# A change to a kernel

A Trainium2 kernel in raw Bass. Each change is traced through the code before it is run; then its result is given, and at the end why.

## The inputs

From the reference program:

~~~python
kernel_name = 'mk_macaron_d2_jaxref_r8_82a42d'
~~~

The reference program's inputs, by name, type and shape:

~~~text
L0_attn_x: float32 [8, 1024, 128]
L0_attn_Wq: float32 [128, 128]
L0_attn_Wk: float32 [128, 128]
L0_attn_Wv: float32 [128, 128]
L0_attn_Wo: float32 [128, 128]
L0_ffn_router_w: float32 [8, 128]
L0_ffn_lora_down: float32 [8, 16, 128]
L0_ffn_lora_up: float32 [8, 128, 16]
L1_attn_W_DQ: float32 [128, 32]
L1_attn_b_DQ: float32 [32]
L1_attn_W_UQ: float32 [32, 1024]
L1_attn_b_UQ: float32 [1024]
L1_attn_W_DKV: float32 [128, 32]
L1_attn_b_DKV: float32 [32]
L1_attn_W_UK: float32 [32, 1024]
L1_attn_b_UK: float32 [1024]
L1_attn_W_UV: float32 [32, 1024]
L1_attn_b_UV: float32 [1024]
L1_attn_W_QR: float32 [32, 256]
L1_attn_b_QR: float32 [256]
L1_attn_W_KR: float32 [128, 32]
L1_attn_b_KR: float32 [32]
L1_attn_W_O: float32 [1024, 128]
L1_attn_b_O: float32 [128]
L1_ffn_weight: float32 [128, 128]
L1_ffn_bias: float32 [128]
~~~

## The kernel

This version passes the check below. Parts that the changes do not touch are left out, as marked.

~~~python
import itertools
from contextlib import ExitStack
import numpy as np
import concourse.bass as bass
from concourse import mybir
F32 = mybir.dt.float32
F32R = mybir.dt.float32r
BF16 = mybir.dt.bfloat16
F8 = mybir.dt.float8e4
I32 = mybir.dt.int32
ALU = mybir.AluOpType
ACT = mybir.ActivationFunctionType
AX_X = mybir.AxisListType.X
P = 128
B, T, C = 8, 1024, 128
NT = T // P
HALF = T // 2
LN_EPS = 1e-5
E, R = 8, 16
W = 64
H0, D0 = 16, 8
NB = T // W
HB = NB // 2
REP = 4
# ... lines 25 to 31 stand in the diff
NQ = C // QB
FP6_UNIT = 2.0 ** 6
NH, DK, DC, DR = 8, 128, 32, 32
KR = DC + DR
QR = 3 * DC
QUARTER = T // 4
SCALE1 = 1.0 / float(np.sqrt(DK + DR))
class Count:
    def __init__(self, sem):
        self.sem, self.n, self.value = sem, 0, {}
    def up(self, key):
        self.n += 1
        self.value[key] = self.n
        return self.sem, 1
    def at(self, key):
        return self.sem, self.value.get(key, 1)
# ... lines 48 to 53 left out
class Engine:
    def __init__(self, engine):
        self.engine, self.seen = engine, {}
    def wait_ge(self, sem, value):
        if self.seen.get(sem.name, 0) < value:
            self.seen[sem.name] = value
            self.engine.wait_ge(sem, value)
# ... lines 61 to 73 left out
        self.tensor_reduce, self.scalar_tensor_tensor = engine.tensor_reduce, engine.scalar_tensor_tensor
        self.bn_stats, self.bn_aggr = engine.bn_stats, engine.bn_aggr
class GpSimdE(Engine):
    def __init__(self, engine):
        super().__init__(engine)
        self.tensor_copy, self.memset = engine.tensor_copy, engine.memset
        self.tensor_tensor, self.tensor_scalar = engine.tensor_tensor, engine.tensor_scalar
STAGES = "awbcmd"
def last_norm(stage, b):
    if b >= 2:
# ... lines 84 to 139 stand in the diff
Q_BUFS, P_BUFS = 3, 8
def low_rank_plan():
    U = B * NH
    PARTS = {"query": 3, "shift": 2, "o": 2, "turn": 2, "cq": 3, "key": 3, "const": 2, "value": 2,
             "back": 2, "proj": 2}
    had, banks = {}, itertools.cycle((6, 7))
    def begin(item):
        j = next(banks)
        before = had.get(j)
        had[j] = item
        return [item, j, before, 1]
    def prepare(b):
        return ([(kind, b, i) for kind in ("turn", "cq", "key") for i in range(2)]
                + [("const", b, 0), ("value", b, 0)])
    def regular(g):
        for kind, i, at in (("query", 0, -15), ("query", 1, -11), ("shift", 0, -6), ("shift", 1, -2), ("o", 0, 15)):
            u, rest = divmod(g - at, NT)
# ... lines 157 to 161 left out
    opening = []
    for item in [("bias", 0, 0)] + prepare(0):
        if item[0] == "bias":
            opening.append(((item, None, None), 1))
            continue
        run = begin(item)
        for part in range(1, PARTS[item[0]] + 1):
            opening.append((tuple(run[:3]), part))
    steps, running, waiting = [], [], []
    g = -PIPELINE
    while g < NT * U + 10 or running or waiting:
        early, late = [], []
        b, r = divmod(g, NT * NH)
        if 0 <= b < B - 1:
            if r < 8:
                early.append(((("norm", b + 1, r + 1), None, None), 1))
            elif r == 8:
                early.append(((("bias", b + 1, 0), None, None), 1))
                waiting += prepare(b + 1)
        if r == (9 if b < B else 7) and 1 <= b <= B:
            waiting += [("back", b - 1, i) for i in range(4)] + [("proj", b - 1, i) for i in range(2)]
        for run in running:
# ... lines 184 to 186 left out
        item = regular(g)
        if item is None and waiting and (g % NT in (0, 3, 4) or g >= NT * U):
            item = waiting.pop(0)
        if item:
            run = begin(item)
# ... lines 192 to 196 left out
def build_program(nc, x_in, w128, w_mla, w64, w33, w1, consts, spread_in, out):
    ctx = ExitStack()
    with ctx:
        def sb(name, shape, dt, where=ctx):
            return where.enter_context(nc.sbuf_tensor(name, shape, dt))
# ... lines 202 to 204 left out
        def signal(name):
            counts.append(Count(new_sem(name)))
            return counts[-1]
        pair = [ctx.enter_context(nc.psum_tensor(f"pair{i}", [P, 1024], F32)) for i in range(4)]
        def bank(j):
            return pair[j // 2][:, (j % 2) * 512:(j % 2) * 512 + 512]
        x = sb("x", [P, B * NT, C], F32)
        yT = sb("yT", [P, B, PADT], F32)
# ... lines 213 to 230 left out
        up_gated = sb("up_gated", [P, 2, C], F32)
        w_mix = sb("w_mix", [P, B, C], F32)
# ... lines 233 to 235 left out
        eye = cst[:, 0:P]
        mask_any, mask_first = cst[:, P:2 * P], cst[:, 2 * P:3 * P]
        o = 3 * P
        slots = cst[:, o:o + 1], cst[:, o + 1:o + 2]
# ... lines 240 to 242 left out
        at = [0]
        def cut(n, src=Wt, rows=P):
# ... lines 245 to 248 left out
        lora_down = cut(C)
        lora_up = cut(C)
        w_qk = cut(P), cut(P)
        wv = cut(P)
        w_dq = cut(QR)
        w_keys = cut(P)
        b_keys = cut(1)
        w_ffn = cut(C)
        b_dq = Wt[0:QR, at[0]:at[0] + 1]
        wo0 = Wt64[:, :].rearrange("p (a n) -> p a n", a=2)
        w_qr = Wt33[:, :].rearrange("p (h i) -> p h i", h=NH)
        b_ffn, b_o, b_dkv = Wt1[:, 0:C], Wt1[:, C:2 * C], Wt1[:, 2 * C:2 * C + DC]
        win = ExitStack()
        queries = sb("queries", [P, 2, QUADS, HB, 2, W], F32R, win)
        keys = sb("keys", [P, 2, QUADS, PADT], F32R, win)
# ... lines 264 to 278 stand in the diff
        w_uq = cut(NH * (QR + 2), Wm).rearrange("p (h i) -> p h i", h=NH)
        w_uk = cut(NH * (DC + 1), Wm).rearrange("p (h i) -> p h i", h=NH)
        w_uv = cut(NH * (DC + 1), Wm).rearrange("p (h i) -> p h i", h=NH)
        w_o = cut(NH * C, Wm).rearrange("p (h i) -> p h i", h=NH)
        nb = NT * NQ
        def quantised_tiles(label):
            with ExitStack() as own:
                tq = sb(f"{label}_tq", [P, 2, nb, QB], F32, own)
                q8 = sb(f"{label}_q8", [P, 2, nb, QB], F8, own)
                scale, rscale = (sb(f"{label}_{n}", [P, 2, nb], F32, own) for n in ("scale", "rscale"))
                xd = sb(f"{label}_xd", [P, 2, nb, QB], F32, own)
                xdT = sb(f"{label}_xdT", [P, 2, T], F32, own)
                return tq, q8, scale, rscale, xd, xdT
# ... lines 292 to 299 left out
        w_out = sb("w_out", [P, 2, C], F32, low)
        bo_row = sb("bo_row", [1, C], F32, low)
        bo_all = sb("bo_all", [P, C], F32, low)
# ... lines 303 to 325 left out
        S_BANKS, T_BANK, O_BANK = (0, 1, 2, 3), 4, 5
# ... lines 327 to 336 left out
        x_dve, x_pool = signal("x_updated_by_dve"), signal("x_updated_by_pool")
        turned, featured = signal("features_turned"), signal("features_copied")
# ... lines 339 to 343 left out
        def y_ready(stage, b):
            return (y_act if stage in "cd" and b >= 2 or stage == "m" and b else y_dve).at((stage, b))
        def norm_stats(e, stage, b, first, last):
            k = b % 2
            if first == 0:
                e.wait_ge(*x_updated(stage, b))
                if last_norm(stage, b):
                    e.wait_ge(*y_ready(*last_norm(stage, b)))
            for t in range(first, last):
                ins = e.bn_stats(stats[:, k, t, :], x[:, b * NT + t, :])
            if last == NT:
                ins.then_inc(*stats_done.up((stage, b)))
# ... lines 356 to 371 left out
        def norm_scale(e, stage, b, first, last):
            k = b % 2
            if first == 0:
                e.wait_ge(*rstd_done.at((stage, b)))
                if y_free(stage, b):
                    e.wait_ge(*y_free(stage, b))
            for t in range(first, last):
                ins = e.tensor_scalar(y[:, k, t, :], x[:, b * NT + t, :], mv[:, k, t, 0:1],
                                      rstd[:, k, t:t + 1], ALU.subtract, ALU.mult)
            if last == NT:
                ins.then_inc(*y_dve.up((stage, b)))
        def norm_pool(e, stage, b, offset=False):
            k = b % 2
            e.wait_ge(*mv_done.at((stage, b)))
            e.tensor_scalar(veps[:, k, :], mv[:, k, :, 1], LN_EPS, None, ALU.add).then_inc(*mean_done.up((stage, b, 0)))
            e.wait_ge(*mean_done.at((stage, b, 0)))
            e.tensor_tensor(rstd[:, k, :], veps[:, k, :], halfneg[:, :], ALU.pow).then_inc(*rstd_done.up((stage, b)))
            if offset:
                e.tensor_scalar(mean_neg[:, k, :], mv[:, k, :, 0], -1.0, None, ALU.mult).then_inc(
                    *mean_done.up((stage, b, 1)))
                e.wait_ge(*mean_done.at((stage, b, 1)))
                e.wait_ge(*rstd_done.at((stage, b)))
                e.tensor_tensor(mean_neg[:, k, :], mean_neg[:, k, :], rstd[:, k, :], ALU.mult).then_inc(
                    *mean_done.up((stage, b, 2)))
        def norm_scale_act(e, stage, b, first, last):
# ... lines 397 to 400 left out
            for t in range(first, last):
                ins = e.activation(y[:, k, t, :], x[:, b * NT + t, :], ACT.Identity, bias=mean_neg[:, k, t:t + 1],
                                   scale=rstd[:, k, t:t + 1])
# ... lines 404 to 408 left out
        def pe_gated(e, L):
            if L == "b":
                e.wait_ge(*exps.at(2 * B * NB - 1))
                e.wait_ge(*x_dve.at(("w", B - 1)))
            else:
                e.wait_ge(*const_landed)
            for b in range(B):
                e.wait_ge(*y_ready(L, b))
                for half in range(2):
                    j = 2 * (b % 2) + half
                    if b >= 2:
                        e.wait_ge(*featured.at((L, b - 2, half)))
                    for t in range(NT // 2):
                        ins = e.transpose(bank(j)[:, t * P:(t + 1) * P], y[:, b % 2, half * (NT // 2) + t, :], eye)
                    ins.then_inc(*turned.up((L, b, half)))
            e.wait_ge(*weights_landed)
            e.wait_ge(*featured.at((L, B - 1, 1)))
# ... lines 426 to 436 left out
            for b in range(B):
                for half in range(2):
                    j = 6 + half
                    if b:
                        e.wait_ge(*x_dve.at((L, b - 1, half)))
# ... lines 442 to 446 left out
        def act_gated(e, L):
            for b in range(B):
                for half in range(2):
                    j = 2 * (b % 2) + half
                    e.wait_ge(*turned.at((L, b, half)))
                    e.activation(yT[:, b, W + half * HALF:W + (half + 1) * HALF], bank(j), ACT.Copy).then_inc(
                        *featured.up((L, b, half)))
            e.wait_ge(*gate_steps.at((L, "d")))
            e.activation(gate_buf[:, 10, 3:4], gate_buf[:, 10, 2:3], ACT.Exp).then_inc(*exp_done.up(L))
# ... lines 456 to 460 left out
        def dve_gated(e, L, n_early):
# ... lines 462 to 476 left out
            e.tensor_reduce(top[:, 0:1], logit, AX_X, ALU.max).then_inc(*gate_steps.up((L, "top")))
            e.wait_ge(*gate_steps.at((L, "top")))
            e.scalar_tensor_tensor(out=eq1, in0=logit, scalar=top[:, 0:1], in1=expert_rank,
                                   op0=ALU.is_equal, op1=ALU.mult).then_inc(*gate_steps.up((L, "eq1")))
            e.wait_ge(*gate_steps.at((L, "eq1")))
            e.tensor_reduce(wm1, eq1, AX_X, ALU.max).then_inc(*gate_steps.up((L, "wm1")))
# ... lines 483 to 485 left out
            e.scalar_tensor_tensor(out=rest, in0=sel1, scalar=-3.0e38, in1=logit, op0=ALU.mult,
                                   op1=ALU.add).then_inc(*gate_steps.up((L, "rest")))
            e.wait_ge(*gate_steps.at((L, "rest")))
            e.tensor_reduce(top2[:, 0:1], rest, AX_X, ALU.max).then_inc(*gate_steps.up((L, "top2")))
            e.wait_ge(*gate_steps.at((L, "top2")))
            e.tensor_tensor(d_, top2[:, 0:1], top[:, 0:1], ALU.subtract).then_inc(*gate_steps.up((L, "d")))
            e.scalar_tensor_tensor(out=eq2, in0=rest, scalar=top2[:, 0:1], in1=expert_rank,
                                   op0=ALU.is_equal, op1=ALU.mult).then_inc(*gate_steps.up((L, "eq2")))
            e.wait_ge(*gate_steps.at((L, "eq2")))
            e.tensor_reduce(wm2, eq2, AX_X, ALU.max).then_inc(*gate_steps.up((L, "wm2")))
# ... lines 496 to 498 left out
            e.tensor_scalar(den, e_, 1.0, None, ALU.add).then_inc(*gate_steps.up((L, "den")))
# ... lines 500 to 502 left out
            e.tensor_tensor(g2, g1, e_, ALU.mult).then_inc(*gate_steps.up((L, "g2")))
            e.tensor_scalar(ga, sel1, g1, None, ALU.mult).then_inc(*gate_steps.up((L, "ga")))
            e.wait_ge(*gate_steps.at((L, "ga")))
            e.scalar_tensor_tensor(out=gb, in0=sel2, scalar=g2, in1=ga, op0=ALU.mult,
                                   op1=ALU.add).then_inc(*gate_steps.up((L, "gb")))
# ... lines 508 to 513 left out
            for b in range(B):
                if b >= 2:
                    e.wait_ge(*mixed.at((L, b - 2)))
                e.tensor_scalar(up_gated[:, b % 2, :], lora_up, gate_col[:, b:b + 1], None,
                                ALU.mult).then_inc(*up_done.up((L, b)))
            e.wait_ge(*mixed.at((L, B - 1)))
            for j in range(2):
                e.tensor_tensor(w_mix[:, 4 * j:4 * j + 4, :], bank(4 + j).rearrange("p (b c) -> p b c", b=4),
                                eye.unsqueeze(1).broadcast_to([P, 4, C]), ALU.add).then_inc(*mix_done.up((L, j)))
            for b in range(B):
                e.wait_ge(*x_updated(L, b))
                for half in range(2):
                    e.wait_ge(*mix_used.at((L, b, half)))
                    xs = x[:, b * NT + half * (NT // 2):b * NT + (half + 1) * (NT // 2), :]
                    ins = e.scalar_tensor_tensor(out=xs, in0=bank(6 + half).rearrange("p (t c) -> p t c", c=C),
                                                 scalar=0.5, in1=xs, op0=ALU.mult, op1=ALU.add)
                    ins.then_inc(*x_dve.up((L, b, half)))
                x_dve.value[L, b] = x_dve.n
                if b == 2:
                    for n in range(n_early):
                        norm_begin_dve(e, after, n)
                if b in (3, 4) and b - 3 < n_early:
                    norm_scale(e, after, b - 3, 0, NT)
        opening_w, plan_w = window_plan()
        part_pe, part_act = signal("window_part_by_pe"), signal("window_part_by_act")
        part_dve, part_pool = signal("window_part_by_dve"), signal("window_part_by_pool")
        spread_done = signal("spread_rounded")
        scored, negated = signal("window_scores"), signal("window_maxima_negated")
# ... lines 542 to 547 stand in the diff
                return
# ... lines 549 to 583 stand in the diff
                for s in range(2):
# ... lines 585 to 715 stand in the diff
            k0 = W * (half * HB + m)
            banks = [S_BANKS[(2 * n + r) % 4] for r in range(2)]
            if n >= 2:
                e.wait_ge(*exps.at(2 * n - 3))
            if m == 0:
                e.wait_ge(*(part_pool if hb else part_act).at(("q", hb, QUADS - 1)))
                e.wait_ge(*part_act.at(("k", hb, QUADS - 1)))
            for r in range(2):
                rows = slice(64 * r, 64 * r + 64)
                mask = mask_bf[rows, 1 if half == m == 0 else 0, :].unsqueeze(1).broadcast_to([W, QUADS, P])
                e.matmul(bank(banks[r]).rearrange("p (q k) -> p q k", q=QUADS), both_rows[rows, :], mask, start=True,
                         stop=False, skip_group_check=True)
            for q in range(QUADS):
                for r in range(2):
                    rows = slice(64 * r, 64 * r + 64)
                    ins = e.matmul(bank(banks[r])[:, q * P:(q + 1) * P],
                                   queries[rows, hb % 2, q, m].rearrange("p s w -> p (s w)"),
                                   keys[rows, b % 2, q, k0:k0 + 2 * W], start=False, stop=True,
                                   skip_group_check=True)
# ... lines 735 to 829 stand in the diff
        xd_turned, xd_copied, products = signal("dequantised_turned"), signal("dequantised_copied"), signal("products")
        amax_bank = bank(7)
        def dve_scale(e, key, src, amax, scale, rscale):
            e.tensor_reduce(amax, src, AX_X, ALU.max, apply_absolute_value=True).then_inc(*q_steps.up((key, "amax")))
            e.wait_ge(*q_steps.at((key, "amax")))
            e.tensor_scalar(scale, amax, FP6_UNIT / 7.5, FP6_UNIT * 1e-30, ALU.mult, ALU.max).then_inc(
                *q_steps.up((key, "scale")))
            e.wait_ge(*q_steps.at((key, "scale")))
            e.reciprocal(rscale, scale).then_inc(*q_steps.up((key, "recip")))
        def pool_scale(e, key, src, n_rows, rscale, tq):
            e.wait_ge(*q_steps.at((key, "recip")))
            e.tensor_tensor(tq, src, rscale.unsqueeze(2).broadcast_to([P, n_rows, QB]), ALU.mult).then_inc(
                *scaled.up(key))
        def act_round(e, key, tq, q8):
            e.wait_ge(*scaled.at(key))
            e.activation(q8, tq, ACT.Identity, bias=below_tie, saturate=False).then_inc(*rounded.up(key))
        def pool_dequantise(e, key, q8, scale, dst, n_rows):
            e.wait_ge(*rounded.at(key))
            e.tensor_tensor(dst, q8, scale.unsqueeze(2).broadcast_to([P, n_rows, QB]), ALU.mult).then_inc(
                *dequant.up(key))
        def dve_quantised(e, L):
            tq, q8, scale, rscale, xd, xdT = quant[L]
            def scale_batch(b):
                k = b % 2
                e.wait_ge(*y_ready(L, b))
                if b >= 2:
                    e.wait_ge(*dequant.at((L, b - 2)))
                dve_scale(e, (L, b), y[:, k].rearrange("p t (b k) -> p (t b) k", k=QB),
                          amax_bank[:, k * nb:(k + 1) * nb], scale[:, k], rscale[:, k])
# ... lines 859 to 866 left out
            for i in range(B + 1):
# ... lines 868 to 875 left out
                if i:
                    b = i - 1
                    e.wait_ge(*x_updated(L, b))
                    for half in range(2):
                        n = b * NT + half * (NT // 2)
                        xs = x[:, n:n + NT // 2, :]
                        e.wait_ge(*products.at((L, b, half)))
                        e.scalar_tensor_tensor(out=xs, in0=bank(4 + (2 * b + half) % 3).rearrange(
                            "p (t c) -> p t c", c=C), scalar=0.5, in1=xs, op0=ALU.mult, op1=ALU.add).then_inc(
                            *x_dve.up((L, b, half)))
                    x_dve.value[L, b] = x_dve.n
        def pool_quantised(e, L):
            tq, q8, scale, rscale, xd, xdT = quant[L]
# ... lines 889 to 910 left out
        def act_quantised(e, L):
            tq, q8, scale, rscale, xd, xdT = quant[L]
# ... lines 913 to 919 left out
            if L == "c":
                act_round(e, "w", tq[:, 1, 0:NQ, :], q8[:, 1, 0:NQ, :])
                e.wait_ge(*xd_turned.at("w"))
                e.activation(wdT, bank(4)[:, 0:P], ACT.Copy).then_inc(*xd_copied.up("w"))
            for b in range(B):
# ... lines 925 to 929 left out
                for half in range(2):
                    e.wait_ge(*xd_turned.at((L, b, half)))
                    e.activation(xdT[:, k, half * HALF:(half + 1) * HALF], bank(2 * k + half), ACT.Copy).then_inc(
# ... lines 933 to 935 left out
        def pe_quantised(e, L):
            xd, xdT = quant[L][4:]
            if L == "c":
                e.wait_ge(*x_dve.at(("b", B - 1)))
                e.wait_ge(*dequant.at("w"))
                e.transpose(bank(4)[:, 0:P], up_gated[:, 0, :], eye).then_inc(*xd_turned.up("w"))
                e.wait_ge(*xd_copied.at("w"))
            else:
                e.wait_ge(*x_dve.at(("m", B - 1)))
            for b in range(B):
# ... lines 946 to 955 left out
                for half in range(2):
                    n = 2 * b + half
                    j = 4 + n % 3
                    if n >= 3:
                        e.wait_ge(*x_dve.at((L, *divmod(n - 3, 2))))
# ... lines 961 to 985 left out
        def low_bank_free(e, before):
# ... lines 987 to 996 left out
            elif kind == "turn":
                e.wait_ge(*featured.at(("m", a, i)))
# ... lines 999 to 1008 left out
            else:
                e.wait_ge(*x_dve.at(("m", a, i)))
        def pe_low_part(e, item, j, before, part):
# ... lines 1012 to 1045 left out
            elif kind == "turn":
                e.wait_ge(*y_ready("m", a))
                for t in range(NT // 2):
                    ins = e.transpose(bank(j)[:, t * P:(t + 1) * P], y[:, a % 2, i * (NT // 2) + t, :], eye)
                ins.then_inc(*turned.up(("m", a, i)))
            elif kind == "cq":
                e.wait_ge(*featured.at(("m", a, 1)))
# ... lines 1053 to 1074 left out
        def act_low_part(e, item, j, before, part):
            kind, a, i = item
            sl = slice(i * HALF, (i + 1) * HALF)
            if kind == "query" and part == 2:
                e.wait_ge(*query_done.at((a, i)))
                queries_free(e, a)
                e.activation(q_hi[:, a % Q_BUFS, sl], bank(j), ACT.Copy).then_inc(*q_hi_done.up((a, i)))
# ... lines 1082 to 1110 left out
        def dve_low_part(e, item, j, before, part):
# ... lines 1112 to 1137 left out
            elif kind == "proj" and part == 2:
                xs = x[:, a * NT + 4 * i:a * NT + 4 * i + 4, :]
# ... lines 1140 to 1168 left out
        def pool_low_part(e, item, j, before, part):
# ... lines 1170 to 1172 left out
            elif kind == "bias":
                xs = x[:, a * NT:(a + 1) * NT, :]
# ... lines 1175 to 1326 left out
            e.tensor_copy(eye_r[:, :], eye).then_inc(*set_low.up("eye"))
# ... lines 1328 to 1450 left out
        def _(eng):
            sync(eng)
        @block.tensor
        def _(eng):
            pe(TensorE(eng))
        @block.vector
        def _(eng):
            dve(VectorE(eng))
        @block.scalar
        def _(eng):
            act(ScalarE(eng))
        @block.gpsimd
        def _(eng):
# ... lines 1464 to 1479 left out
    kind = np.arange(4)[None, :, None, None]
# ... lines 1481 to 1483 left out
    part = np.where(kind < 2, product // 2, product % 2)
    take = (feature == (4 * quad + head) * D0 + d) & (part == kind % 2)
    return take.astype(np.float32).reshape(C, 4 * QUADS * P)
def kernel(**inputs):
# ... lines 1488 to 1491 left out
        return np.concatenate(parts, axis=-1)
    def by_head(m, n):
        return m.reshape(m.shape[0], NH, n).transpose(2, 1, 0)
    wv = w["L0_attn_Wv"].T.reshape(C, QUADS, 2, 2 * D0).transpose(0, 2, 1, 3).reshape(C, C)
# ... lines 1496 to 1522 left out
~~~

## The check

Each version is built for the chip and then run in the instruction-level simulator with its race detector on. The run must end, and the outputs must be finite and agree with the reference within bounds. A version can fail by a data race, a semaphore race, a deadlock, NaN or inf, wrong values, a read of memory that it has not written, or a refusal by the build. The simulator fills memory that was never written with NaN and refuses most reads of bytes that still belong to an earlier tile. The race detector takes semaphore waits and drains, with what follows from them, as order. Queue order serves between TensorE's matmuls and transposes, except in the row-tile case below; on another engine it does not order a compute instruction's write after an earlier compute instruction's read, whatever the distance. It also counts as data races, when nothing orders them, two engines on one PSUM bank and 32-partition quadrant, reads included; two matmuls from different row tiles of one tiling mode into one bank and quadrant; and two Pool instructions in which different Q7 cores both read or both write the same 16 partitions, the cores being counted from each operand's start partition. A wait on an engine's compute instruction covers its earlier compute instructions. Most reads of SBUF or PSUM bytes last written under another tensor's name are refused, padding included.

## Change 1, to the kernel above

~~~diff
--- before.py
+++ after.py
@@ -25,7 +25,7 @@
 QUADS = H0 // 4
 G = H0 // 2
 VW = 2 * D0 + 1
-P_TURNED = 6
+P_TURNED = 8
 SCALE0 = float(D0) ** -0.5
 PADT = W + T
 QB = 32
@@ -84,56 +84,48 @@
         return stage, b - 2
     i = STAGES.index(stage)
     return (STAGES[i - 1], B - 2 + b) if i else None
+PAIRS = B * NB
 def window_plan():
-    PARTS = {"turn": 3, "once": 3, "q": 2, "k": 2, "v": 2, "back": 2, "out": 4}
-    had = {}
-    def start(item, j):
+    had, begun = {}, {}
+    def place(item, j, n):
         before = had.get(j)
-        had[j] = item
-        return [item, j, before, 0]
-    def part_of(run):
-        run[3] += 1
-        return tuple(run[:3]), run[3]
+        had[j], begun[item] = item, n
+        return item, j, before
     def projections(hb):
         return ([("once", hb, w) for w in range(2)]
-                + [(kind, hb, q) for q in range(QUADS) for kind in ("q", "k")]
-                + [("v", hb, i) for i in range(2)])
-    opening = []
-    for n, item in enumerate([("turn", 0, 0)] + projections(0)):
-        run = start(item, (6, 7)[(n - 1) % 2 if n else 0])
-        opening += [part_of(run) for _ in range(PARTS[item[0]])]
-    units = 2 * B * NB
-    waiting, outs, active, norm, steps = [], [], {}, None, []
-    for i in range(units + 24):
-        now = {"norm": None, "parts": []}
-        if i % (2 * HB) == 0:
-            hb = i // (2 * HB)
-            if hb % 2 == 0 and hb // 2 + 1 < B:
-                norm = [hb // 2 + 1, 0]
-            if hb + 1 < 2 * B:
-                waiting += projections(hb + 1)
-        if norm:
-            norm[1] += 1
-            now["norm"] = tuple(norm)
-            if norm[1] == 8:
-                waiting.append(("turn", norm[0], 0))
-                norm = None
+                + [(kind, hb, i) for kind in ("q", "k") for i in range(QUADS)])
+    def fits(item, j, n):
+        kind, hb, _ = item
+        if kind in ("once", "proj") and j == 7:
+            return False
+        needs = {"once": ("turn", hb // 2, 1), "q": ("once", hb, 0), "k": ("once", hb, 1)}.get(kind)
+        return needs is None or begun.get(needs, n) < n
+    opening = [place(item, 6 + n % 2, -1) for n, item in enumerate(
+        [("turn", 0, 0), ("turn", 0, 1)] + projections(0) + [("v", 0, 0), ("v", 0, 1)])]
+    outs, first, last, steps = [], [], [], []
+    for n in range(PAIRS + 7):
+        hb, m = divmod(n, HB)
+        if m == 0 and hb + 1 < 2 * B:
+            if hb % 2:
+                first += [("turn", (hb + 1) // 2, half) for half in range(2)]
+            first += projections(hb + 1)
+            last += [("v", hb + 1, i) for i in range(2)]
+        if n % 4 == 0 and 0 <= n - 8 < PAIRS:
+            outs.append(("out", n // 4 - 2, 0))
+        if n % 8 == 5 and 0 <= n - 13 < PAIRS:
+            outs.append(("proj", n // 8 - 1, 0))
+        slots = []
         for j in (6, 7):
-            if j in active:
-                now["parts"].append(part_of(active[j]))
-                kind, a, _ = active[j][0]
-                if active[j][3] == PARTS[kind]:
-                    del active[j]
-                    if kind == "back" and a % 2 == 1:
-                        outs.append(("out", a // 2, 0))
-        for j in (6, 7):
-            if j not in active and (outs or waiting) and (i % 2 == j % 2 or len(active) == 0):
-                active[j] = start((outs or waiting).pop(0), j)
-                now["parts"].append(part_of(active[j]))
-        if i % 4 == 2 and 0 <= i - 10 < units:
-            outs.append(("back", (i - 10) // 4, 0))
-        steps.append(now)
-    assert not (waiting or outs or active)
+            for queue in (outs, first, last):
+                item = next((item for item in queue if fits(item, j, n)), None)
+                if item:
+                    queue.remove(item)
+                    slots.append(place(item, j, n))
+                    break
+            else:
+                slots.append(None)
+        steps.append(slots)
+    assert not (outs or first or last)
     return opening, steps
 ROW_LEAD = 13
 PIPELINE = 15
@@ -264,15 +256,16 @@
         vals = sb("vals", [P, 2, HB, G, VW], F32, win)
         o_n = w_mix[:, 4:8, :].rearrange("p b c -> p (b c)").rearrange(
             "p (k m g d) -> p k m g d", k=2, m=4, g=G)
-        q_parts = sb("q_parts", [P, 2, HALF], F32, win)
         once = sb("once", [P, 2, 2, HALF], F32R, win)
         spread = sb("spread", [P, 4, QUADS, P], F32R, win)
         prob = sb("prob", [P, 4, QUADS, P], F32, win)
-        pT = sb("pT", [P, P_TURNED, QUADS, P], F32, win)
+        turned_keep = yT[:, 2:8, :].rearrange("p b c -> p (b c)")
+        pT = turned_keep[:, 0:P_TURNED * QUADS * P].rearrange("p (k q m) -> p k q m", k=P_TURNED, q=QUADS)
+        q_parts = turned_keep[:, P_TURNED * QUADS * P:][:, 0:QUADS * HALF].rearrange("p (i c) -> p i c", i=QUADS)
         o_turned_w = w_mix[:, 0:4, :]
-        mx_neg = sb("mx_neg", [P, 2, QUADS], F32, win)
+        mx_neg = sb("mx_neg", [P, 4, QUADS], F32, win)
         rsum = sb("rsum", [P, 2, 4, QUADS], F32, win)
-        oT = sb("oT", [G * D0, 2, 4, W], F32, win)
+        oT = sb("oT", [G * D0, 2, 2, 4, W], F32, win)
         win.close()
         Wm = sb("Wm", list(w_mla.shape), F32)
         at[0] = 0
@@ -542,6 +535,7 @@
         exps, p_turned = signal("window_exponentials"), signal("window_probabilities_turned")
         p_taken, weighed = signal("window_turned_copied"), signal("window_weighed")
         o_taken, inverted, divided = signal("window_weighed_copied"), signal("window_inverse"), signal("window_divided")
+        o_back = signal("window_weighed_turned_back")
         units = 2 * B * NB
         def window_bank_free(e, before):
             if before is None:
@@ -549,35 +543,27 @@
             kind, a, i = before
             if kind == "once":
                 e.wait_ge(*part_dve.at(before))
-            elif kind == "out":
+            elif kind == "proj":
                 e.wait_ge(*x_dve.at(("w out", a)))
             elif kind == "turn":
-                e.wait_ge(*featured.at(("w", a, 1)))
-            elif kind == "back":
-                e.wait_ge(*divided.at(a))
+                e.wait_ge(*featured.at(("w", a, i)))
             else:
                 e.wait_ge(*part_act.at(before))
-        def pe_window_part(e, item, j, before, part):
+        def pe_window_part(e, item, j, before):
             kind, hb, i = item
             b, half = divmod(hb, 2)
-            if kind == "turn" and part <= 2:
-                b, half = hb, part - 1
-                if half == 0:
-                    window_bank_free(e, before)
-                    e.wait_ge(*y_ready("w", b))
-                else:
-                    e.wait_ge(*featured.at(("w", b, 0)))
+            window_bank_free(e, before)
+            if kind == "turn":
+                e.wait_ge(*y_ready("w", hb))
                 for t in range(NT // 2):
-                    ins = e.transpose(bank(j)[:, t * P:(t + 1) * P], y[:, b % 2, half * (NT // 2) + t, :], eye)
-                ins.then_inc(*turned.up(("w", b, half)))
-            elif kind == "once" and part == 1:
-                window_bank_free(e, before)
+                    ins = e.transpose(bank(j)[:, t * P:(t + 1) * P], y[:, hb % 2, i * (NT // 2) + t, :], eye)
+                ins.then_inc(*turned.up(("w", hb, i)))
+            elif kind == "once":
                 e.wait_ge(*featured.at(("w", b, 1)))
-                e.matmul(bank(j), w_qk[i], yT[:, b, W + half * HALF:W + (half + 1) * HALF], start=True,
+                e.matmul(bank(j), w_qk[i], yT[:, b % 2, W + half * HALF:W + (half + 1) * HALF], start=True,
                          stop=True, skip_group_check=True).then_inc(*part_pe.up(item))
-            elif kind in ("q", "k") and part == 1:
+            elif kind in ("q", "k"):
                 which = 0 if kind == "q" else 1
-                window_bank_free(e, before)
                 if hb == i == 0:
                     e.wait_ge(*spread_done.at(0))
                 e.wait_ge(*part_dve.at(("once", hb, which)))
@@ -585,131 +571,138 @@
                     ins = e.matmul(bank(j), spread[:, 2 * which + s, i, :], once[:, which, s, :], start=s == 0,
                                    stop=s == 1, skip_group_check=True)
                 ins.then_inc(*part_pe.up(item))
-            elif kind == "v" and part == 1:
-                window_bank_free(e, before)
+            elif kind == "v":
                 for m in range(4):
                     n = half * HB + 4 * i + m
-                    ins = e.matmul(bank(j)[:, m * P:(m + 1) * P], yT[:, b, W * n:W * n + 2 * W], wv, start=True,
+                    ins = e.matmul(bank(j)[:, m * P:(m + 1) * P], yT[:, b % 2, W * n:W * n + 2 * W], wv, start=True,
                                    stop=True, skip_group_check=True)
                 ins.then_inc(*part_pe.up(item))
-            elif kind == "back" and part == 1:
-                window_bank_free(e, before)
-                e.wait_ge(*o_taken.at(hb))
-                for t in range(4):
-                    ins = e.transpose(bank(j)[:, t * P:(t + 1) * P], o_turned_w[:, t, :], eye)
-                ins.then_inc(*part_pe.up(item))
-            elif kind == "out" and part == 1:
-                window_bank_free(e, before)
+            elif kind == "out":
                 e.wait_ge(*divided.at(2 * hb + 1))
                 for m in range(4):
                     ins = e.transpose(bank(j)[0:G * D0, m * P:(m + 1) * P],
                                       o_n[:, hb % 2, m].rearrange("p g d -> p (g d)"), eye)
-                ins.then_inc(*part_pe.up((*item, 1)))
-            elif kind == "out" and part == 3:
-                e.wait_ge(*part_act.at(item))
-                for n in range(2):
+                ins.then_inc(*part_pe.up(item))
+            else:
+                e.wait_ge(*part_act.at(("out", 2 * hb + 1, 0)))
+                for n in range(4):
                     for a in range(2):
                         ins = e.matmul(bank(j)[:, n * C:(n + 1) * C],
-                                       oT[:, a, 2 * n:2 * n + 2, :].rearrange("p m w -> p (m w)"),
+                                       oT[:, n // 2, a, n % 2 * 2:n % 2 * 2 + 2, :].rearrange("p m w -> p (m w)"),
                                        wo0[:, a, :], start=a == 0, stop=a == 1, skip_group_check=True)
-                ins.then_inc(*part_pe.up((*item, 3)))
-        def act_window_part(e, item, j, before, part):
+                ins.then_inc(*part_pe.up(item))
+        def act_window_part(e, item, j):
             kind, hb, i = item
             b, half = divmod(hb, 2)
-            if kind == "turn" and part >= 2:
-                b, half = hb, part - 2
-                e.wait_ge(*turned.at(("w", b, half)))
-                e.activation(yT[:, b, W + half * HALF:W + (half + 1) * HALF], bank(j), ACT.Copy).then_inc(
-                    *featured.up(("w", b, half)))
-            elif kind == "once" and part == 2:
-                e.wait_ge(*part_pe.at(item))
+            if kind == "turn":
+                e.wait_ge(*turned.at(("w", hb, i)))
+                e.activation(yT[:, hb % 2, W + i * HALF:W + (i + 1) * HALF], bank(j), ACT.Copy).then_inc(
+                    *featured.up(("w", hb, i)))
+                return
+            e.wait_ge(*part_pe.at(item))
+            if kind == "once":
+                if hb:
+                    e.wait_ge(*part_pe.at(("q" if i == 0 else "k", hb - 1, QUADS - 1)))
                 e.activation(once[:, i, 0, :], bank(j), ACT.Copy, scale=(SCALE0, 1.0)[i]).then_inc(*part_act.up(item))
-            elif kind == "q" and part == 2:
-                e.wait_ge(*part_pe.at(item))
-                if hb == 0:
-                    for s in range(2):
-                        ins = e.activation(queries[:, 0, i, :, s, :], bank(j).rearrange("p (n w) -> p n w", w=W),
-                                           ACT.Copy, scale=slots[s])
-                    ins.then_inc(*part_act.up(item))
-                    return
-                if (hb, i) >= (1, 2):
-                    e.wait_ge(*part_pool.at(("q", hb, i - 2) if i >= 2 else ("q", hb - 1, i + 2)))
-                e.activation(q_parts[:, i % 2, :], bank(j), ACT.Copy).then_inc(*part_act.up(item))
-            elif kind == "k" and part == 2:
-                e.wait_ge(*part_pe.at(item))
+            elif kind == "q" and hb == 0:
+                for s in range(2):
+                    ins = e.activation(queries[:, 0, i, :, s, :], bank(j).rearrange("p (n w) -> p n w", w=W),
+                                       ACT.Copy, scale=slots[s])
+                ins.then_inc(*part_act.up(item))
+            elif kind == "q":
+                if hb >= 2:
+                    e.wait_ge(*part_pool.at(("q", hb - 1, i)))
+                e.activation(q_parts[:, i, :], bank(j), ACT.Copy).then_inc(*part_act.up(item))
+            elif kind == "k":
                 if b >= 2:
                     e.wait_ge(*scored.at(2 * HB * (2 * (b - 2) + 2) - 1))
                 e.activation(keys[:, b % 2, i, W + half * HALF:W + (half + 1) * HALF], bank(j),
                              ACT.Copy).then_inc(*part_act.up(item))
-            elif kind == "v" and part == 2:
-                e.wait_ge(*part_pe.at(item))
+            elif kind == "v":
                 if hb >= 2:
                     e.wait_ge(*weighed.at(2 * HB * (hb - 1) // 4 - 1))
                 whole = bank(j).rearrange("p (n g v) -> p n g v", n=4, g=G)
                 e.activation(vals[:, hb % 2, 4 * i:4 * i + 4, :, 0:2 * D0], whole, ACT.Copy).then_inc(
                     *part_act.up(item))
-            elif kind == "out" and part == 2:
-                e.wait_ge(*part_pe.at((*item, 1)))
-                if hb:
-                    e.wait_ge(*part_pe.at(("out", hb - 1, 0, 3)))
-                e.activation(oT[:, :].rearrange("p a m w -> p m a w"),
+            elif kind == "out":
+                if hb >= 2:
+                    e.wait_ge(*part_pe.at(("proj", hb // 2 - 1, 0)))
+                e.activation(oT[:, hb % 2].rearrange("p a m w -> p m a w"),
                              bank(j)[0:G * D0, :].rearrange("p (m a w) -> p m a w", m=4, a=2),
                              ACT.Copy).then_inc(*part_act.up(item))
-        def dve_window_part(e, item, j, before, part):
+        def dve_window_part(e, item, j):
             kind, hb, i = item
-            if kind == "once" and part == 3:
+            if kind == "once":
                 e.wait_ge(*part_act.at(item))
                 e.scalar_tensor_tensor(out=once[:, i, 1, :], in0=bank(j), scalar=(SCALE0, 1.0)[i],
                                        in1=once[:, i, 0, :], op0=ALU.mult, op1=ALU.subtract).then_inc(
                     *part_dve.up(item))
-            elif kind == "back" and part == 2:
-                dve_divide(e, hb, j, item)
-            elif kind == "out" and part == 4:
-                b = hb // 4
-                e.wait_ge(*part_pe.at((*item, 3)))
+            elif kind == "proj":
+                b = hb // 2
+                e.wait_ge(*part_pe.at(item))
                 e.wait_ge(*x_dve.at(("a", b)))
-                xs = x[:, 2 * hb:2 * hb + 2, :]
-                e.tensor_tensor(xs, bank(j)[:, 0:2 * C].rearrange("p (t c) -> p t c", t=2), xs,
-                                ALU.add).then_inc(*x_dve.up(("w out", hb)))
-                if hb % 4 == 3:
+                xs = x[:, 4 * hb:4 * hb + 4, :]
+                e.tensor_tensor(xs, bank(j).rearrange("p (t c) -> p t c", t=4), xs, ALU.add).then_inc(
+                    *x_dve.up(("w out", hb)))
+                if hb % 2 == 1:
                     x_dve.value["w", b] = x_dve.n
+        def pool_window_part(e, item):
+            kind, hb, i = item
+            e.wait_ge(*part_act.at(item))
+            if hb >= 2:
+                e.wait_ge(*scored.at(2 * HB * (hb - 1) - 1))
+            for s in range(2):
+                ins = e.tensor_scalar(queries[:, hb % 2, i, :, s, :],
+                                      q_parts[:, i, :].rearrange("p (n w) -> p n w", w=W), slots[s], None, ALU.mult)
+            ins.then_inc(*part_pool.up(item))
         def pe_window(e):
             e.wait_ge(*x_dve.at(("a", B - 1)))
-            for (item, j, before), part in opening_w:
-                pe_window_part(e, item, j, before, part)
+            for item, j, before in opening_w:
+                pe_window_part(e, item, j, before)
             e.wait_ge(*set_dve.at("mask"))
             e.wait_ge(*set_pool.at("window"))
-            for i, step in enumerate(plan_w):
-                if i % 2 == 0 and i < units:
-                    pe_window_scores(e, i // 2)
-                if 0 <= i - 3 < units:
-                    u = i - 3
-                    e.wait_ge(*exps.at(u))
-                    if u:
-                        e.wait_ge(*p_taken.at(u - 1))
-                    for q in range(QUADS):
-                        ins = e.transpose(bank(T_BANK)[:, q * P:(q + 1) * P], prob[:, u % 4, q, :], eye)
-                    ins.then_inc(*p_turned.up(u))
-                if i % 4 == 1 and 0 <= i - 9 < units:
-                    pe_window_weigh(e, (i - 9) // 4)
-                for (item, j, before), part in step["parts"]:
-                    pe_window_part(e, item, j, before, part)
+            for n, items in enumerate(plan_w):
+                if n < PAIRS:
+                    pe_window_scores(e, n)
+                if 0 <= 2 * n - 3 < units:
+                    pe_window_turn(e, 2 * n - 3)
+                if n % 2 == 0 and 0 <= n - 4 < PAIRS:
+                    pe_window_weigh(e, n // 2 - 2)
+                if n % 2 == 1 and 0 <= n - 5 < PAIRS:
+                    pe_window_back(e, n // 2 - 2)
+                for slot in items:
+                    if slot:
+                        pe_window_part(e, *slot)
+                if 0 <= 2 * n - 2 < units:
+                    pe_window_turn(e, 2 * n - 2)
+        def pe_window_turn(e, u):
+            e.wait_ge(*exps.at(u))
+            if u:
+                e.wait_ge(*p_taken.at(u - 1))
+            for q in range(QUADS):
+                ins = e.transpose(bank(T_BANK)[:, q * P:(q + 1) * P], prob[:, u % 4, q, :], eye)
+            ins.then_inc(*p_turned.up(u))
         def pe_window_weigh(e, k):
             if k:
-                e.wait_ge(*o_taken.at(k - 1))
+                e.wait_ge(*divided.at(k - 1))
             else:
                 e.wait_ge(*set_dve.at("o bank"))
             e.wait_ge(*p_taken.at(4 * k + 3))
             for u in range(4 * k, 4 * k + 4):
                 n, r = divmod(u, 2)
                 hb, m = divmod(n, HB)
-                if m == r == 0:
-                    e.wait_ge(*part_act.at(("v", hb, 1)))
+                if m % 4 == r == 0:
+                    e.wait_ge(*part_act.at(("v", hb, m // 4)))
                 for q in range(QUADS):
                     ins = e.matmul(bank(O_BANK)[q * DC:q * DC + VW, (u % 4) * P:(u % 4 + 1) * P],
                                    vals[:, hb % 2, m, r * QUADS + q, :], pT[:, u % P_TURNED, q, :], start=True,
                                    stop=True, skip_group_check=True)
             ins.then_inc(*weighed.up(k))
+        def pe_window_back(e, k):
+            e.wait_ge(*o_taken.at(k))
+            for t in range(4):
+                ins = e.transpose(bank(O_BANK)[:, t * P:(t + 1) * P], o_turned_w[:, t, :], eye)
+            ins.then_inc(*o_back.up(k))
         def pe_window_scores(e, n):
             hb, m = divmod(n, HB)
             b, half = divmod(hb, 2)
@@ -735,95 +728,97 @@
                     if q == QUADS - 1:
                         ins.then_inc(*scored.up(2 * n + r))
         def act_window(e):
-            for (item, j, before), part in opening_w:
-                act_window_part(e, item, j, before, part)
-            for i, step in enumerate(plan_w):
-                if 0 <= i - 2 < units:
-                    u = i - 2
-                    e.wait_ge(*negated.at(u))
-                    if u >= 4:
-                        e.wait_ge(*p_turned.at(u - 4))
-                    for q in range(QUADS):
-                        ins = e.activation(prob[:, u % 4, q, :], bank(S_BANKS[u % 4])[:, q * P:(q + 1) * P], ACT.Exp,
-                                           bias=mx_neg[:, u % 2, q:q + 1])
-                    ins.then_inc(*exps.up(u))
-                for (item, j, before), part in step["parts"]:
-                    act_window_part(e, item, j, before, part)
-                if i % 4 == 2 and 0 <= i - 10 < units:
-                    k = (i - 10) // 4
-                    e.wait_ge(*weighed.at(k))
-                    if k:
-                        e.wait_ge(*part_pe.at(("back", k - 1, 0)))
-                    e.activation(o_turned_w.rearrange("p t c -> p (t c)"), bank(O_BANK), ACT.Copy).then_inc(
-                        *o_taken.up(k))
+            for item, j, before in opening_w:
+                act_window_part(e, item, j)
+            for n, items in enumerate(plan_w):
+                for r in range(2):
+                    if n < PAIRS:
+                        act_window_exponentials(e, 2 * n + r)
+                    if r == 1 and n % 2 == 0 and 0 <= n - 4 < PAIRS:
+                        k = n // 2 - 2
+                        e.wait_ge(*weighed.at(k))
+                        if k:
+                            e.wait_ge(*o_back.at(k - 1))
+                        e.activation(o_turned_w.rearrange("p t c -> p (t c)"), bank(O_BANK), ACT.Copy).then_inc(
+                            *o_taken.up(k))
+                    if items[r]:
+                        item, j, before = items[r]
+                        act_window_part(e, item, j)
+        def act_window_exponentials(e, u):
+            e.wait_ge(*negated.at(u))
+            if u >= 4:
+                e.wait_ge(*p_turned.at(u - 4))
+            for q in range(QUADS):
+                ins = e.activation(prob[:, u % 4, q, :], bank(S_BANKS[u % 4])[:, q * P:(q + 1) * P], ACT.Exp,
+                                   bias=mx_neg[:, u % 4, q:q + 1])
+            ins.then_inc(*exps.up(u))
         def dve_window(e):
             e.memset(bank(O_BANK), 0.0).then_inc(*set_dve.up("o bank"))
             e.wait_ge(*spread_landed)
             e.tensor_copy(spread[:, :, :, :], prob[:, :, :, :]).then_inc(*spread_done.up(0))
-            for (item, j, before), part in opening_w:
-                dve_window_part(e, item, j, before, part)
-            for i, step in enumerate(plan_w):
-                if 0 <= i - 4 < units:
-                    u = i - 4
-                    e.wait_ge(*p_turned.at(u))
-                    if u >= P_TURNED:
-                        e.wait_ge(*weighed.at((u - P_TURNED) // 4))
-                    e.tensor_copy(pT[:, u % P_TURNED].rearrange("p q k -> p (q k)"), bank(T_BANK)).then_inc(
-                        *p_taken.up(u))
-                if 0 <= i - 1 < units:
-                    u = i - 1
-                    e.wait_ge(*scored.at(u))
-                    if u >= 2:
-                        e.wait_ge(*exps.at(u - 2))
-                    e.tensor_reduce(mx_neg[:, u % 2, :], bank(S_BANKS[u % 4]).rearrange("p (q k) -> p q k", q=QUADS),
-                                    AX_X, ALU.max, negate=True).then_inc(*negated.up(u))
-                if step["norm"]:
-                    b, part = step["norm"]
-                    if part in (1, 2):
-                        norm_stats(e, "w", b, 4 * (part - 1), 4 * part)
-                    elif part == 3:
+            for item, j, before in opening_w:
+                dve_window_part(e, item, j)
+            for n, items in enumerate(plan_w):
+                if n and plan_w[n - 1][0]:
+                    item, j, before = plan_w[n - 1][0]
+                    dve_window_part(e, item, j)
+                if n < PAIRS:
+                    dve_window_max(e, 2 * n)
+                if 0 <= 2 * n - 3 < units:
+                    dve_window_take(e, 2 * n - 3)
+                if n < PAIRS:
+                    dve_window_max(e, 2 * n + 1)
+                if 0 <= 2 * n - 2 < units:
+                    dve_window_take(e, 2 * n - 2)
+                if n % 2 == 1 and 0 <= n - 5 < PAIRS:
+                    dve_divide(e, n // 2 - 2)
+                b, r = n // (2 * HB) + 1, n % (2 * HB)
+                if b < B:
+                    if r < 4:
+                        norm_stats(e, "w", b, 2 * r, 2 * r + 2)
+                    elif r == 4:
                         norm_aggregate(e, "w", b)
-                    elif part in (7, 8):
-                        norm_scale(e, "w", b, 4 * (part - 7), 4 * (part - 6))
-                for (item, j, before), part in step["parts"]:
-                    dve_window_part(e, item, j, before, part)
-                if i == units + 2:
+                    elif r in (6, 7):
+                        norm_scale(e, "w", b, 4 * (r - 6), 4 * (r - 5))
+                if n == PAIRS:
                     norm_begin_dve(e, "b", 0)
-                if i == units + 5:
+                if n == PAIRS + 3:
                     norm_scale(e, "b", 0, 0, NT)
-        def dve_divide(e, k, j, item):
-            whole = bank(j).rearrange("p (u q v) -> p u q v", u=4, q=QUADS)
+        def dve_window_take(e, u):
+            e.wait_ge(*p_turned.at(u))
+            if u >= P_TURNED:
+                e.wait_ge(*weighed.at((u - P_TURNED) // 4))
+            e.tensor_copy(pT[:, u % P_TURNED].rearrange("p q k -> p (q k)"), bank(T_BANK)).then_inc(*p_taken.up(u))
+        def dve_window_max(e, u):
+            e.wait_ge(*scored.at(u))
+            if u >= 4:
+                e.wait_ge(*exps.at(u - 4))
+            e.tensor_reduce(mx_neg[:, u % 4, :], bank(S_BANKS[u % 4]).rearrange("p (q k) -> p q k", q=QUADS),
+                            AX_X, ALU.max, negate=True).then_inc(*negated.up(u))
+        def dve_divide(e, k):
+            whole = bank(O_BANK).rearrange("p (u q v) -> p u q v", u=4, q=QUADS)
             into = o_n[:, k // 2 % 2, k % 2 * 2:k % 2 * 2 + 2].rearrange("p m (r q) d -> p (m r) q d", r=2)
-            e.wait_ge(*part_pe.at(item))
+            e.wait_ge(*o_back.at(k))
             if k >= 2:
                 e.wait_ge(*divided.at(k - 2))
             e.reciprocal(rsum[:, k % 2], whole[:, :, :, VW - 1]).then_inc(*inverted.up(k))
             e.wait_ge(*inverted.at(k))
             if k >= 4:
-                e.wait_ge(*part_pe.at(("out", k // 2 - 2, 0, 1)))
+                e.wait_ge(*part_pe.at(("out", k // 2 - 2, 0)))
             for a in range(2):
                 rows = slice(64 * a, 64 * a + 64)
                 ins = e.tensor_tensor(into[rows], whole[rows, :, :, a * D0:(a + 1) * D0],
                                       rsum[rows, k % 2].unsqueeze(3).broadcast_to([W, 4, QUADS, D0]), ALU.mult)
             ins.then_inc(*divided.up(k))
-        def pool_window_part(e, item):
-            kind, hb, i = item
-            e.wait_ge(*part_act.at(item))
-            if hb >= 2:
-                e.wait_ge(*scored.at(2 * HB * (hb - 1) - 1))
-            for s in range(2):
-                ins = e.tensor_scalar(queries[:, hb % 2, i, :, s, :],
-                                      q_parts[:, i % 2, :].rearrange("p (n w) -> p n w", w=W), slots[s], None,
-                                      ALU.mult)
-            ins.then_inc(*part_pool.up(item))
         def pool_window(e):
-            for i, step in enumerate(plan_w):
-                if step["norm"] and step["norm"][1] == 3:
-                    norm_pool(e, "w", step["norm"][0])
-                for (item, j, before), part in step["parts"]:
-                    if item[0] == "q" and item[1] and part == 2:
-                        pool_window_part(e, item)
-                if i == units + 2:
+            for n, items in enumerate(plan_w):
+                for slot in items:
+                    if slot and slot[0][0] == "q":
+                        pool_window_part(e, slot[0])
+                b, r = n // (2 * HB) + 1, n % (2 * HB)
+                if b < B and r == 4:
+                    norm_pool(e, "w", b)
+                if n == PAIRS:
                     norm_pool(e, "b", 0)
         q_steps, scaled = signal("quantise_steps"), signal("quantise_scaled")
         rounded, dequant = signal("quantise_rounded"), signal("dequantised")
~~~

### Trace

1. Hunks in order.
 - Constants: `P_TURNED` goes from 6 to 8.
 - `window_plan`: rewritten as one step per pair, with two slots (bank 6, bank 7), queues `outs`, `first`, `last`, and a `fits` rule.
 - Buffers: `pT` and `q_parts` become views of `yT[:, 2:8, :]`; `mx_neg` has 4 slots; `oT` is doubled.
 - Signals: `o_back` is added.
 - Window parts: "back" leaves banks 6/7 for `O_BANK`; "out" is split into "out" and "proj"; yT is indexed `b % 2`.
 - Engine loops of PE, ACT, DVE and Pool: rewritten around n; `dve_divide` reads `O_BANK`.

2. Do the views fit? PADT = 64 + 1024 = 1088, so `yT[:, 2:8]` holds 6 x 1088 = 6528 words. pT takes 8 x 4 x 128 = 4096 and q_parts 4 x 512 = 2048, together 6144. They fit, and both are read and written under yT's own name. `[:, 0:P_TURNED * QUADS * P]` and the following slice are disjoint.

3. Can pT or q_parts overwrite yT data still wanted by gated stage "a"? DVE's first pT write waits `p_turned.at(u)`, and ACT's first q_parts write waits `part_pe.at(item)`. Both PE instructions come after the stage "a" matmuls on PE, so those reads are covered. pT slot reuse: u = 8 waits `weighed.at((8 - 8) // 4)`, which covers units 0 to 3, including slot 0's old user. The slot reuse closes on the wait under `if u >= P_TURNED:`.

4. O_BANK now carries weigh, ACT copy, transpose back and divide. Weigh k waits `divided.at(k - 1)`, the ACT copy waits `weighed.at(k)`, the transposes wait `o_taken.at(k)`, and divide waits `o_back.at(k)`. That is a closed chain, so no two engines meet in the bank. Rows 17 to 31 of each quadrant now hold old transposed values instead of zeros. They become columns v = 17 to 31, and divide reads only v = 0 to 16. They are finite, and divide does not read them.

5. mx_neg: the write of u waits `exps.at(u - 4)`, which matches four slots. Score banks: pair n waits `exps.at(2 * n - 3)`, the last reader of pair n-2's banks. oT: out hb waits proj `hb // 2 - 1`, the last reader of slot hb % 2. In proj, tile n takes `oT[:, n // 2, a, n % 2 * 2:...]`, giving token tile 4*hb + n, which agrees with `x[:, 4 * hb:4 * hb + 4, :]`.

6. Does DVE miss a bank-7 part? It runs only `plan_w[n - 1][0]`, but `if kind in ("once", "proj") and j == 7: return False` keeps those kinds in slot 0. The last proj is queued at n = 133 (133 // 8 - 1 = 15) and DVE serves it at n = 134, the last trip of range(135). Closed.

7. The plan must place every q and k of half-batch hb before pair 8*hb, because `pe_window_scores` is the first thing PE does in step n. At m == 0 it waits for `("q", hb, QUADS - 1)` and `part_act.at(("k", hb, QUADS - 1))`. Nothing in `window_plan` enforces this. The only assertion, `assert not (outs or first or last)`, checks that the queues end empty. Does the schedule meet it? T // W = 16 blocks, HB = 8, QUADS = 4.

8. Phase hb = 0, n = 0 to 7, placing parts of half-batch 1. No outs yet.
 - n=0: bank 6 once0; bank 7 v0 (once is barred there, q and k need an earlier once).
 - n=1: once1, q0.
 - n=2: q1, q2.
 - n=3: q3, k0.
 - n=4: k1, k2.
 - n=5: k3, v1.
 - n=6 and 7: empty.
 All are placed before pair 8, so the wait for half-batch 1 is satisfiable.

9. Phase hb = 1, n = 8 to 15, placing half-batch 2. `if hb % 2:` puts turn (1,0) and turn (1,1) first, then once0, once1, q0 to q3, k0 to k3; `last` gets v0, v1. Outs: n=8 gives out 0, n=12 gives out 1, n=13 gives proj 0 (13 // 8 - 1 = 0).
 - n=8: out 0; turn half 0.
 - n=9: turn half 1; once barred, q and k unready, so v0.
 - n=10: once0; once1 barred from bank 7, q needs begun 10 < 10, so v1.
 - n=11: once1; q0.
 - n=12: out 1; q1.
 - n=13: proj 0; q2.
 - n=14: q3; k0.
 - n=15: k1; k2.
 k3 of half-batch 2 is still queued. The count agrees: 2 turns + 10 + 2 v + 2 outs + 1 proj = 17 items for 16 slots.

10. At n = 16 the plan gives bank 6 to out 2 and bank 7 to `("k", 2, 3)`, the head of `first`. On PE, step 16 starts with `pe_window_scores(e, 16)`: hb = 2, m = 0. Its wait is on `part_act.at(("k", 2, 3))`. That increment is made by ACT in `act_window_part` after `e.wait_ge(*part_pe.at(item))` for the same item. Its matmul is issued by `pe_window_part` later in PE's step 16, behind the blocked wait. PE waits for ACT, and ACT waits for an instruction PE has not reached.

11. Could the wait be weaker than it looks? `at` returns `self.value.get(key, 1)`; PE's key is one that ACT does record, and how values are known before ACT's code is emitted stands in left-out lines. With the recorded value, ACT's earlier parts (up to k2 at n = 15) fall short of it: the remaining increments, out 2 and k3, both sit behind the blocked scores. `Engine.wait_ge` skips only a value already waited for, and no earlier PE wait reached this one. Could another engine break the cycle? Only ACT increments `part_act`, so no.

12. The v parts read yT with no featured wait of their own. For v (2,0) at n=9 the previous user of bank 7 is turn (1,0), so `window_bank_free` waits `featured.at(("w", 1, 0))`, and its columns 0 to 320 lie in the padding and that half. v (2,1) follows once0, which waits for both halves. No race there.

13. Weighing: buffer aliasing, the O_BANK chain and slot reuse all close in the places traced. The overfull odd phase does not: PE is forecast to stop at pair 16, waiting on the copy of a key projection it has scheduled behind that wait, on every schedule. No earlier fault was found, so a deadlock is expected first.

Verdict before the run: it deadlocks (chance of passing: 4 in 100).

### Result

The version deadlocked.

~~~text
DeadlockException: Deadlock detected!
simulate(): machine quiescent with 40 timeline(s) still parked — deadlock:
  core 0 I-16544: parked on SemWait { wait: SyncWait { sync_type: semaphore, id: 138, ant_name: Some("window_scores"), wait_mode: sem_ge_imm, wait_value: Some(33), wait_reg: None }, receive_overhead_ns: 11 }
  core 0 I-23011: parked on SemWait { wait: SyncWait { sync_type: semaphore, id: 139, ant_name: Some("window_maxima_negated"), wait_mode: sem_ge_imm, wait_value: Some(33), wait_reg: None }, receive_overhead_ns: 4 }
  core 0 I-28779: parked on SemWait { wait: SyncWait { sync_type: semaphore, id: 134, ant_name: Some("window_part_by_act"), wait_mode: sem_ge_imm, wait_value: Some(43), wait_reg: None }, receive_overhead_ns: 8 }
  core 0 I-68: parked on SemWait { wait: SyncWait { sync_type: semaphore, id: 121, ant_name: Some("x_updated_by_dve"), wait_mode: sem_ge_imm, wait_value: Some(32), wait_reg: None }, receive_overhead_ns: 0 }
  core 0 I-898: parked on SemWait { wait: SyncWait { sync_type: semaphore, id: 134, ant_name: Some("window_part_by_act"), wait_mode: sem_ge_imm, wait_value: Some(39), wait_reg: None }, receive_overhead_ns: 29 }
[cut]
~~~

## Trying a fix

Steps 9 and 10 found it. `window_part_by_act` 39 is ("k", 2, 3); DVE's `window_scores` 33 and ACT's `window_maxima_negated` 33 are unit 32, pair 16. Repair: let "once" use bank 7, saving one slot before pair 16, and let DVE serve both slots. The message is cut.

~~~diff
--- before.py
+++ after.py
@@ -97,5 +97,5 @@
     def fits(item, j, n):
         kind, hb, _ = item
-        if kind in ("once", "proj") and j == 7:
+        if kind == "proj" and j == 7:
             return False
         needs = {"once": ("turn", hb // 2, 1), "q": ("once", hb, 0), "k": ("once", hb, 1)}.get(kind)
@@ -760,7 +760,8 @@
                 dve_window_part(e, item, j)
             for n, items in enumerate(plan_w):
-                if n and plan_w[n - 1][0]:
-                    item, j, before = plan_w[n - 1][0]
-                    dve_window_part(e, item, j)
+                for slot in plan_w[n - 1] if n else ():
+                    if slot:
+                        item, j, before = slot
+                        dve_window_part(e, item, j)
                 if n < PAIRS:
                     dve_window_max(e, 2 * n)
~~~

Step 10 now takes both "once" parts of half-batch 2, so k2 and k3 fill step 15; v (2, 1) moves to step 22, before its weighing at step 24. Later odd phases repeat this, and all queues drain. DVE serves a bank-7 "once" one step later, before PE needs it. The main risk is a fault past pair 16 that the deadlock hid, in aliasing or later stages. Chance of passing: 80 in 100.

The patched version passed the check.

The run confirms both edits together, neither alone; the patched version was not run on a chip. The patch cures the fault: `("k", 2, 3)` gets a slot in step 15, and no wait is added. It gives up the rule that DVE serves bank 6 only, and v (2, 1) goes later. Steps 8 to 15 stay full, and `assert not (outs or first or last)` still checks no deadline; one belongs there.

## Why change 1 failed

No instruction may wait on one whose own producer stands later in the same queue. The rule comes from the code: PE runs `pe_window_scores(e, n)` before the parts of step n, so every query and key projection of half-batch hb needs a step before step 8*hb.

Before the change, `waiting.append(("turn", norm[0], 0))` queued a batch's turn during the even half-batch before it, so the odd one carried no turns. A chip would hang too.

The trace in hindsight. The forecast of the trace was right, and steps 9 and 10 decided it. Step 11 leaned on left-out lines for how `at` knows a value recorded later; the printed 39 settles that the recorded value was used. The patched version passed, which bears out the cause. Its pass also runs the buffer views, the `O_BANK` chain and the slot reuse of steps 2 to 6 past pair 16, under a slightly different plan.

To carry over. When a hand-built slot plan interleaves projections with the work that waits on them, count items against slots in the fullest phase and check that each item's slot precedes its first wait on the same queue; an assertion that the queues end empty does not show this.
